# Attention block, expert-mixed Winograd convolutions and a selective state-space scan

A Trainium2 kernel in Tile, and a series of changes to it. Each change is traced through the code, then its result is given.

The kernel runs three stages over three batch items in the order `(2, 1, 0)`: an attention and MLP block, two rounds of transformed 3x3 convolutions, and a chunked state-space scan. In the last section the ScalarE writes decay factors into three PSUM tiles called `slots`, and the VectorE scans each of them into a state tile `hs` taken from `hsp` with three buffers. Column 0 of each state tile carries the state of the previous chunk, and column 0 of each slot is zero, so one scan of `CH + 1` columns starts from that state. `keep_order` chains the instructions of PE, VectorE, ScalarE and GpSimd in code order from `mark` onward. One further edge makes `last_write`, a vector instruction of the convolution section, follow the first scan.

## The inputs

The reference program's inputs, by name, type and shape:

~~~text
x: float32 [3, 256, 48, 48]
L0_conv_cv1_w: float32 [256, 256]
L0_conv_cv1_g: float32 [256]
L0_conv_cv1_b: float32 [256]
L0_conv_cv1_m: float32 [256]
L0_conv_cv1_v: float32 [256]
L0_conv_n1_g: float32 [2, 128]
L0_conv_n1_b: float32 [2, 128]
L0_conv_qkv_w: float32 [2, 384, 128]
L0_conv_qkv_b: float32 [2, 384]
L0_conv_proj_w: float32 [2, 128, 128]
L0_conv_proj_b: float32 [2, 128]
L0_conv_n2_g: float32 [2, 128]
L0_conv_n2_b: float32 [2, 128]
L0_conv_f1_w: float32 [2, 256, 128]
L0_conv_f1_b: float32 [2, 256]
L0_conv_f2_w: float32 [2, 128, 256]
L0_conv_f2_b: float32 [2, 128]
L0_conv_cv2_w: float32 [256, 512]
L0_conv_cv2_g: float32 [256]
L0_conv_cv2_b: float32 [256]
L0_conv_cv2_m: float32 [256]
L0_conv_cv2_v: float32 [256]
L1_conv_routing_ws: float32 [256, 8]
L1_conv_weight: float32 [8, 256, 256, 3, 3]
L2_conv_weight: float32 [256, 256, 3, 3]
L2_conv_bias: float32 [256]
L3_conv_norm_w: float32 [256]
L3_conv_norm_b: float32 [256]
L3_conv_in_proj_w: float32 [1024, 256]
L3_conv_conv_w: float32 [512, 1, 4]
L3_conv_conv_b: float32 [512]
L3_conv_x_proj_w: float32 [48, 512]
L3_conv_dt_proj_w: float32 [512, 16]
L3_conv_dt_proj_b: float32 [512]
L3_conv_A_log: float32 [512, 16]
L3_conv_D_param: float32 [512]
L3_conv_out_proj_w: float32 [256, 512]
~~~

## The kernel

This version passes the check below. Parts that the changes do not touch are left out, as marked.

~~~python
import numpy as np
from contextlib import ExitStack
import concourse.bass as bass
import concourse.tile as tile
from concourse import mybir
from concourse.masks import make_identity
from concourse._compat import with_exitstack
F32 = mybir.dt.float32
I32 = mybir.dt.int32
AF = mybir.ActivationFunctionType
ALU = mybir.AluOpType
AX = mybir.AxisListType
PSUM = bass.MemoryType.PSUM
P = 128
B = 3
HW = 48
N = HW * HW
CT = 2
NB = 2
HEADS = 4
HD = 32
SCALE = HD ** -0.5
CH = 384
NCH = N // CH
NT = N // P
TW = HW // 4
PW = TW + 1
HR = HW // 2
HN = HR * TW
TAPS = 9
EXPERTS = 8
DI = 4
DS = 16
DTR = 16
DCONV = 4
XH = CH + DCONV - 1
SUM_MIN, SUM_MAX = 1e-18, 1e18
SCH = [(c * 512, min(512, N - c * 512)) for c in range((N + 511) // 512)]
VEC_WIDTHS = [
# ... lines 40 to 46 left out
VEC_AT, NVEC = {}, 0
# ... lines 48 to 59 left out
ORDER = (2, 1, 0)
# ... lines 61 to 84 left out
):
    nc = tc.nc
    const = ctx.enter_context(tc.tile_pool(name="const", bufs=1))
    small = ctx.enter_context(tc.tile_pool(name="small", bufs=2))
    dram = ctx.enter_context(tc.tile_pool(name="dram", bufs=2, space=bass.MemoryType.DRAM))
    late_pools, last_pools = ExitStack(), ExitStack()
    def late_pool(name, bufs=1, stack=late_pools):
        return stack.enter_context(tc.tile_pool(name=name, bufs=bufs, side="right"))
    nc.scalar.preload_act_table_set("silu_and_others")
    vec = const.tile([P, NVEC], F32, name="vec")
    nc.sync.dma_start(vec, vecs)
    def v(name, i=0, n=1):
        at = VEC_AT[name] + i
        return vec[:, at : at + n]
    ident = const.tile([P, P], F32, name="ident")
    make_identity(nc, ident)
    gmat = const.tile([P, P], F32, name="gmat")
# ... lines 102 to 111 left out
    ones = const.tile([P, P], F32, name="ones")
    nc.gpsimd.memset(ones, 1.0)
    mean2 = const.tile([P, P], F32, name="mean2")
    nc.gpsimd.memset(mean2, 1.0 / (CT * P))
    mhalf = const.tile([P, 2], F32, name="mhalf")
    nc.gpsimd.memset(mhalf, -0.5)
    epst = const.tile([P, 1], F32, name="epst")
    nc.gpsimd.memset(epst, 1e-5)
    rwt = const.tile([P, CT, EXPERTS], F32, name="rwt")
    nc.sync.dma_start(rwt, rw.rearrange("(t p) e -> p t e", p=P))
    xs = {}
    ycat = [dram.tile([P, 3, N], F32, name=f"ycat{b}", bufs=1) for b in range(B)]
    xd = [dram.tile([P, CT, N], F32, name=f"xd{b}", bufs=1) for b in range(B)]
    norm3 = {}
    def rsqrt_eps(var, n):
        ve = small.tile([P, 2], F32, name="ve")
        nc.vector.tensor_scalar(ve[:, :n], var, 1e-5, None, ALU.add)
        r = small.tile([P, 2], F32, name="rstd")
        nc.gpsimd.tensor_tensor(r[:, :n], ve[:, :n], mhalf[:, :n], ALU.pow)
        return r[:, :n]
    def norm_steps(views, mat, psum, tag, stats=None, known=None):
        n = len(views)
        mv = known
        if known is None:
            mv = small.tile([P, 2, 2], F32, name="mv")
        for i, view in enumerate(views if known is None else ()):
            if stats is None:
                st = small.tile([P, NCH, 6], F32, name="bnst")
# ... lines 140 to 145 left out
        ps = psum.tile([P, 512], F32, tag=tag, name="ps_gm")
        nc.tensor.matmul(ps[:, :n], mat, mv[:, :n, 0], start=True, stop=True)
        gm = small.tile([P, 2], F32, name="gm")
        nc.vector.tensor_copy(gm[:, :n], ps[:, :n])
        d = small.tile([P, 2], F32, name="gd")
# ... lines 151 to 154 left out
        ps2 = psum.tile([P, 512], F32, tag=tag, name="ps_gv")
# ... lines 156 to 158 left out
    def at_once(steps):
        try:
            while True:
                next(steps)
        except StopIteration as end:
            return end.value
    def norm_stats(*args):
        return at_once(norm_steps(*args))
    def group_norm_steps(b, psum, tag, stats=None, known=None):
# ... lines 168 to 170 left out
        sc = small.tile([P, CT], F32, name="gsc", bufs=4)
        nc.vector.tensor_copy(sc, rstd)
        sh = small.tile([P, CT], F32, name="gsh", bufs=4)
        nc.vector.scalar_tensor_tensor(sh, gm, -1.0, rstd, ALU.mult, ALU.mult)
        return mv, sc, sh
    def group_norm(*args):
        return at_once(group_norm_steps(*args))
    def chunk(t, c):
        return t[:, c * CH : (c + 1) * CH]
    def exp_ln_tables():
        nc.scalar.preload_act_table_set("natural_log_exp_and_others")
    listed = nc.cur_bb.bb.instructions
# ... lines 183 to 185 left out
    def sixth(sc, sh):
        t = small.tile([P, 2, CT], F32, name="six", bufs=4)
        nc.vector.tensor_scalar(t[:, 0, :], sc, 1.0 / 6.0, None, ALU.mult)
        nc.vector.tensor_scalar(t[:, 1, :], sh, 1.0 / 6.0, None, ALU.mult)
        return t[:, 0, :], t[:, 1, :]
    def part_of_kernel(src, ct, dx):
        t = wst.tile([P, 3 * 256], F32, name="wconv")
        nc.sync.dma_start(t, src[ct * P : (ct + 1) * P, dx * 768 : (dx + 1) * 768])
        return t.rearrange("p (y o) -> p y o", y=3)
    def kernel_transform(u, ct):
        g0, g1, g2 = u[:, 0, :, ct, :], u[:, 1, :, ct, :], u[:, 2, :, ct, :]
        t = wst.tile([P, 3 * 256], F32, name="wconv").rearrange("p (y o) -> p y o", y=3)
# ... lines 198 to 203 left out
    def mixed(b, pool, shared=False):
        u = weights[b] = pool.tile([P, 6, 3, CT, 256], F32, name="u")
        for e in range(EXPERTS):
            for ct in range(CT):
                for dx in range(3):
# ... lines 209 to 211 left out
                    if shared and ct == CT - 1 and dx == 2:
                        flat = wt.rearrange("p y o -> p (y o)")
                        each = tmp.tile([P, P], F32, name="each")
# ... lines 215 to 235 left out
    def plain(pool):
        u = weights[B] = pool.tile([P, 6, 3, CT, 256], F32, name="u")
# ... lines 238 to 248 left out
    def input_transform(b, h, sc, sh):
        rows = HR + 2
        size = rows * PW
        t = pad.tile([P, 4, CT * size + 2], F32, name="xpad")
# ... lines 253 to 265 left out
        def column(j, at):
            return t[:, j, at : at + CT * size].rearrange("p (r c) -> p r c", c=PW)[:, :, :TW]
        d = [column(j, at) for j, at in ((3, 0), (0, 1), (1, 1), (2, 1), (3, 1), (0, 2))]
        vt = vp.tile([P, 6, CT, (HR + 2) * TW], F32, name="vt")
        o = [vt[:, i].rearrange("p t (r c) -> p (t r) c", c=TW) for i in range(6)]
        c = pad.tile([P, CT * rows, TW], F32, name="wc")
        e = pad.tile([P, CT * rows, TW], F32, name="we")
# ... lines 273 to 286 left out
    def routing(b, psum, tag, stats):
        mv, sc, sh = yield from group_norm_steps(b, psum, tag, stats)
        norms[b] = sixth(sc, sh)
        pooled = small.tile([P, CT], F32, name="pooled")
# ... lines 291 to 293 left out
        pr = psum.tile([P, 512], F32, tag=tag, name="ps_r")
        for ct in range(CT):
            pbc = small.tile([P, P], F32, name="pbc", bufs=1)
# ... lines 297 to 300 left out
        r = route[b] = const.tile([P, EXPERTS], F32, name=f"route{b}")
        nc.scalar.activation(r, pr[:, :EXPERTS], AF.Sigmoid)
    with ExitStack() as l0:
        wpool = l0.enter_context(tc.tile_pool(name="w0", bufs=1))
        fpool = l0.enter_context(tc.tile_pool(name="fpool", bufs=2))
        ypool = l0.enter_context(tc.tile_pool(name="ypool", bufs=3))
        curpools, cur = {}, {}
        for b in range(B):
            curpools[b] = l0.enter_context(ExitStack())
            pool = curpools[b].enter_context(tc.tile_pool(name=f"cur{b}", bufs=1))
            cur[b] = pool.tile([P, N], F32, name=f"cur{b}")
        early = l0.enter_context(ExitStack())
        epool = early.enter_context(tc.tile_pool(name="w0e", bufs=1))
        mean1 = wpool.tile([P, P], F32, name="mean1")
        nc.gpsimd.memset(mean1, 1.0 / P)
        w0a = epool.tile([P, W0_SPLIT], F32, name="w0a")
        w0b = wpool.tile([P, NW0 - W0_SPLIT], F32, name="w0b")
        pj = epool.tile([P, NB, P], F32, name="pj")
        def w(name, at, n):
            a = W0_AT[name] + at
            if a < W0_SPLIT:
                return w0a[:, a : a + n]
            return w0b[:, a - W0_SPLIT : a - W0_SPLIT + n]
        def batch_norm(pre):
            sc = const.tile([P, 2], F32, name=f"{pre}sc")
            r = rsqrt_eps(v(f"{pre}_v", 0, 2), 2)
            nc.vector.tensor_tensor(sc, r, v(f"{pre}_g", 0, 2), ALU.mult)
            sh = const.tile([P, 2], F32, name=f"{pre}sh")
# ... lines 329 to 333 left out
        with ExitStack() as p1:
            xin = p1.enter_context(tc.tile_pool(name="xin", bufs=2))
            y1p = p1.enter_context(tc.tile_pool(name="y1p", bufs=2))
            ps = p1.enter_context(tc.tile_pool(name="ps0", bufs=5, space=PSUM))
            def shifts(b, sh, bb):
                pb = ps.tile([P, 512], F32, tag="s", name="ps_b1")
# ... lines 340 to 347 left out
            for b in ORDER:
                xb = xin.tile([P, CT, N], F32, name="xb")
# ... lines 350 to 361 left out
                sh = small.tile([P, CT], F32, name="gsh", bufs=4)
                nc.vector.scalar_tensor_tensor(sh, gm, -1.0, rstd, ALU.mult, ALU.mult)
                ws = y1p.tile([P, CT, 256], F32, name="cv1s", bufs=2)
# ... lines 365 to 368 left out
                bb = small.tile([P, 2], F32, name="bb")
                y1 = y1p.tile([P, N], F32, name="y1")
                for c in range(NCH):
                    for m, dst in ((0, y1), (1, cur[b])):
                        pm = ps.tile([P, 512], F32, tag="s", name="ps_y")
# ... lines 374 to 387 left out
        pss = psums.enter_context(tc.tile_pool(name="pss", bufs=3, space=PSUM))
        psa = psums.enter_context(tc.tile_pool(name="psa", bufs=1, space=PSUM))
        psm = psums.enter_context(tc.tile_pool(name="psm", bufs=1, space=PSUM))
        def pair():
            return pss.tile([P, 2, 512], F32, tag="s", name="ps_s")
        def one():
            return psm.tile([P, 512], F32, tag="m", name="ps_m")
        def channel_norm(b, g, beta, stats=None):
            _, gm, rstd = yield from norm_steps([cur[b]], mean1, psm, "m", stats)
            sc = small.tile([P, 1], F32, name="csc", bufs=4)
            nc.vector.tensor_tensor(sc, rstd, g, ALU.mult)
            sh = small.tile([P, 1], F32, name="csh", bufs=4)
# ... lines 400 to 403 left out
        def mlp_weights(i, b, stats=None):
            sc, sh = yield from channel_norm(b, v("n2_g", i), v("n2_b", i), stats)
            wf = fpool.tile([P, 256], F32, name=f"wf{b}", bufs=1)
# ... lines 407 to 413 left out
            fb = fpool.tile([P, 2], F32, name=f"fb{b}", bufs=1)
            nc.vector.tensor_tensor(fb, pb[:, :2], v("f1_b", i * 2, 2), ALU.add)
            mlp[b] = wf, fb
        def hidden(b, c):
            wf, fb = mlp[b]
            f = fpool.tile([P, 2, CH], F32, name="f")
# ... lines 420 to 428 left out
        def add_back(i, b, c, f):
            pf = psa.tile([P, 512], F32, name="acc")
# ... lines 431 to 436 left out
        with ExitStack() as p2:
            vpool = p2.enter_context(tc.tile_pool(name="vpool", bufs=1))
            kpool = p2.enter_context(tc.tile_pool(name="kpool", bufs=2))
            ppool = p2.enter_context(tc.tile_pool(name="ppool", bufs=5))
            work = p2.enter_context(tc.tile_pool(name="work", bufs=2))
            if not exact:
                sums = vpool.tile([P, 3 * NB * len(SCH) * 16], F32, name="sums")
                nc.gpsimd.memset(sums, 1.0)
            for i in range(NB):
                wn, qkb = {}, {}
                def projection_weights(i, b, wn=wn, qkb=qkb):
                    wq = w("qkv", i * 384, 384)
                    sc, sh = at_once(channel_norm(b, v("n1_g", i), v("n1_b", i)))
                    t = wn[b] = work.tile([P, 384], F32, name=f"wn{b}", bufs=1)
                    nc.vector.tensor_scalar(t, wq, sc, None, ALU.mult)
                    pb = one()
                    if b < 2:
# ... lines 454 to 457 left out
                        bt = qkb[b] = small.tile([P, 3], F32, name=f"qkb{b}")
# ... lines 459 to 461 left out
                    else:
                        shb = work.tile([P, P], F32, name="shb", bufs=1)
                        nc.vector.tensor_scalar(shb, ones, sh, None, ALU.mult)
                        nc.tensor.matmul(pb[:, :384], shb, wq, start=True, stop=True)
                        vb = qkb[b] = work.tile([P, 384], F32, name="vb", bufs=1)
                        nc.sync.dma_start(vb, qkvb[i : i + 1, :].broadcast_to([P, 384]))
                        nc.vector.tensor_tensor(vb, pb[:, :384], vb, ALU.add)
                def key_steps(g):
                    kt = kpool.tile([P, N], F32, name="kt")
# ... lines 471 to 482 left out
                def keys(g):
                    return list(key_steps(g))[-1]
                def queries(g, at, n):
# ... lines 486 to 490 left out
                    q = work.tile([P, 512], F32, name="q", bufs=3)
# ... lines 492 to 502 left out
                def attention(kts):
                    jobs = [(g, c) for g in ORDER for c in range(len(SCH))]
                    def tiles(c, group):
                        n = SCH[c][1]
                        per = 512 // n
                        return [(group * per + j, slice(j * n, (j + 1) * n)) for j in range(per)]
                    def scores(job, kt, q, group):
                        g, c = job
                        n = SCH[c][1]
                        p = ppool.tile([P, HEADS, 512], F32, tag="p", name="pt")
# ... lines 513 to 533 left out
                    def strips(n):
                        return [slice(at, at + P) for at in range(0, n, P)]
# ... lines 536 to 544 left out
                    def take_sums(old):
                        n = old.n
                        t = work.tile([P, 512], F32, name="den", bufs=1)
# ... lines 548 to 552 left out
                    def slot(old):
                        g, c = old.job
                        k = ((i * 3 + g) * len(SCH) + c) * 16
                        return slice(k, k + old.n // HD)
                    def invert_sums(old):
# ... lines 558 to 560 left out
                        rows = dram.tile([HEADS, n], F32, name=f"inv{n}")
# ... lines 562 to 564 left out
                        old.rs = work.tile([P, 512], F32, name="rs")
# ... lines 566 to 570 left out
                    def normalise(old):
                        o = old.o[:, : old.n]
                        nc.vector.tensor_tensor(o, o, old.rs[:, : old.n], ALU.mult)
# ... lines 574 to 580 left out
                    def bank_of(k, name):
                        setattr(k, name, one())
                    def project_strip(old, cols):
                        column_tiles(old.pp, pj[:, i, :], old.o, cols)
# ... lines 585 to 596 left out
                    def take_query(job):
                        g = job.job[0]
                        q = job.q = work.tile([P, 512], F32, name="q", bufs=3)
# ... lines 600 to 603 left out
                    def accumulated(old):
                        old.o = work.tile([P, 512], F32, name="o", bufs=3)
                        nc.vector.tensor_copy(old.o[:, : old.n], old.acc[:, : old.n])
                    def count_chunk(b, c):
                        nc.vector.bn_stats(stats[b][:, c, :], chunk(cur[b], c))
                    def new_job(at):
                        k = Job()
                        k.job, k.n = jobs[at], SCH[jobs[at][1]][1]
                        k.groups = NT * k.n // 512
                        return k
                    def plan_of(at):
                        plan = {}
                        def put(group, f, *args):
                            plan.setdefault(group, []).append((f, args))
# ... lines 618 to 651 left out
                        if not last:
# ... lines 653 to 659 left out
                            put(7 if short else 16, take_query, nxt)
                        waiting.append(at)
                        return plan
                    known, waiting = {0: new_job(0)}, []
                    stats = {
                        b: work.tile([P, NCH, 6], F32, name=f"stats{b}", bufs=1) for b in (2, 1)
# ... lines 666 to 682 left out
                    for at, job in enumerate(jobs):
                        g, c = job
                        k = known[at]
                        k.part = work.tile([P, HEADS, 512], F32, name="part")
                        plan = plan_of(at)
                        for group in range(k.groups):
# ... lines 689 to 693 left out
                            if group == 0:
                                if old:
                                    accumulated(old)
                                k.acc = psa.tile([P, 512], F32, name="acc")
# ... lines 698 to 722 left out
                    old.rs = work.tile([P, 512], F32, name="rs")
# ... lines 724 to 736 left out
                def attend_exact(g, kt):
                    for nt in range(NT):
                        q = queries(g, nt * P, P)
                        acc = psa.tile([P, 512], F32, name="acc")
                        for h in range(HEADS):
                            r = slice(h * HD, (h + 1) * HD)
                            mx = small.tile([P, len(SCH)], F32, name="mx")
                            sm = small.tile([P, len(SCH)], F32, name="sm")
# ... lines 745 to 755 left out
                            nm = small.tile([P, 1], F32, name="nm")
                            nc.vector.tensor_reduce(nm, mx, AX.X, ALU.max, negate=True)
                            pr = ppool.tile([P, N], F32, tag="p", name="pr")
# ... lines 759 to 763 left out
                            tot = small.tile([P, 1], F32, name="tot")
# ... lines 765 to 767 left out
                            for m0 in range(0, NT, 4):
# ... lines 769 to 774 left out
                                ptb = work.tile([P, 4, P], F32, name="ptb")
# ... lines 776 to 782 left out
                        o = work.tile([P, 512], F32, name="o")
# ... lines 784 to 792 left out
                vt = vpool.tile([P, NT, 384], F32, name="vt")
# ... lines 794 to 836 left out
            if not exact:
                ext = small.tile([P, 2], F32, name="ext")
# ... lines 839 to 845 left out
        pss = l0.enter_context(tc.tile_pool(name="pss2", bufs=2, space=PSUM))
        psa = l0.enter_context(tc.tile_pool(name="psa2", bufs=3, space=PSUM))
        psm = l0.enter_context(tc.tile_pool(name="psm2", bufs=1, space=PSUM))
# ... lines 849 to 853 left out
        for b in ORDER:
            xs[b] = xpools[b].tile([P, CT, N], F32, name=f"x{b}")
        def parts(b, c):
            yc = ypool.tile([P, 3, CH], F32, name="yc")
            nc.scalar.dma_start(yc, ycat[b][:, :, c * CH : (c + 1) * CH])
            xc = ypool.tile([P, CT, CH], F32, name="xc")
# ... lines 860 to 878 left out
        def take_stats(b, c, stats):
            for m in range(2):
                nc.vector.bn_stats(stats[m][:, c, :], chunk(xs[b][:, m, :], c))
# ... lines 882 to 896 left out
        for n, b in enumerate(ORDER):
# ... lines 898 to 905 left out
            stats = [
                small.tile([P, NCH, 6], F32, name=f"xst{m}", bufs=2) for m in range(CT)
# ... lines 908 to 933 left out
    psg = ctx.enter_context(tc.tile_pool(name="psg", bufs=1, space=PSUM))
    rooms, w3v, chunks, stored = {}, {}, {}, set()
    def room(k, name):
        return rooms[name][k.at % len(rooms[name])]
# ... lines 938 to 949 left out
    def w3_rooms():
        block = upools[0].tile([P, 6, 3, CT, 256], F32, name="u")
# ... lines 952 to 959 left out
        pieces = [wst.tile([P, 3 * 256], F32, name="wconv") for _ in range(6)]
# ... lines 961 to 978 left out
    def x2_rooms():
        block = xpools[2].tile([P, CT, N], F32, name="x2").rearrange("p a b -> p (a b)")
        for name, t in divide(
            block, ("u", P, (DI, CH)), ("dtu", P, (DI, CH)), ("dt", P, (DI, CH))
        ):
            rooms[name] = [t]
    def tap_matrices(m):
        for k in range(DCONV):
            at = m * DCONV + k
            nc.scalar.activation(
                w3v["taps"][:, m, k, :], ident, AF.Copy, scale=w3v["convc"][:, at : at + 1]
            )
    def x1_rooms():
        block = xpools[1].tile([P, CT, N], F32, name="x1").rearrange("p a b -> p (a b)")
        for name, t in divide(
            block, ("bc0", P, (4, CH)), ("bc1", P, (4, CH)), ("sz", P, (DI, CH))
        ):
            rooms[name] = [t]
    def w(name, at, n):
        a = W3_AT[name] + at
        return w3v["w3sb"][:, a : a + n]
# ... lines 1000 to 1008 left out
        def __init__(self):
            self.second, self.y_out = {}, {}
    whole = [psg.tile([P, 512], F32, name=f"ps_g{j}") for j in range(2)]
# ... lines 1012 to 1026 left out
    def square_mean(k):
        for ct in range(CT):
            nc.tensor.matmul(
                bank[1], mean2, k.sq[:, ct, :], start=ct == 0, stop=ct == CT - 1
            )
    def centre(k):
        for ct in range(CT):
            nc.scalar.copy(k.xg[:, ct, :], bank[ct])
        k.sq = room(k, "sq")
        nc.scalar.activation(k.sq, k.xg, AF.Square)
    def inverse_root(k):
        var = bank[1]
        nc.scalar.activation(var, var, AF.Ln, bias=epst)
        nc.scalar.activation(var, var, AF.Exp, scale=-0.5)
    def normalise(k):
        rs = bank[1].unsqueeze(1).broadcast_to([P, CT, CH])
        nc.vector.tensor_tensor(k.xg, k.xg, rs, ALU.mult)
    def tokens(k):
# ... lines 1045 to 1047 left out
        else:
            nc.scalar.copy(xn[:, :, : DCONV - 1], k.before.xn[:, :, CH:])
        for ct in range(CT):
            nc.scalar.activation(
# ... lines 1052 to 1054 left out
    def project_x(k, m):
        for ct in range(CT):
            nc.tensor.matmul(
                whole[m % 2][:, :XH], w3v["winx"][:, ct, m * P : (m + 1) * P], k.xn[:, ct, :],
                start=ct == 0, stop=ct == CT - 1,
            )
    def take_x(k, m):
        nc.scalar.copy(w3v["xi"][:, m % 3, :], whole[m % 2][:, :XH])
    def taps(k, m):
        for tap in range(DCONV):
            nc.tensor.matmul(
                bank[m % 2], w3v["taps"][:, m, tap, :], w3v["xi"][:, m % 3, tap : tap + CH],
                start=tap == 0, stop=tap == DCONV - 1,
            )
    def take_u(k, m):
        if m == 0:
            k.u = room(k, "u")
        nc.scalar.activation(
            k.u[:, m, :], bank[m % 2], AF.Identity, bias=v("conv_b", m)
        )
    def silu(t):
        nc.scalar.activation(t, t, AF.Silu)
        exp_ln_tables()
    def project_u(k):
        for m in range(DI):
            nc.tensor.matmul(
                bank[0][:96], w("x", m * 96, 96), k.u[:, m, :],
                start=m == 0, stop=m == DI - 1,
            )
    def take_dbc(k):
        dbc = k.dbc = room(k, "dbc")
        nc.scalar.activation(
            dbc, bank[0][:96], AF.Identity, bias=ident[:96, DTR : DTR + 1]
        )
        bcd = dram.tile([2, DS, CH], F32, name="bcd")
        k.bc = []
        for j in range(2):
            nc.sync.dma_start(bcd[j], dbc[32 * (j + 1) : 32 * (j + 1) + DS, :])
            t = room(k, f"bc{j}")
            for i in range(4):
                src = bcd[j].rearrange("(g i) n -> i g n", i=4)[i : i + 1]
                nc.sync.dma_start(t[32 * i : 32 * i + 32], src.broadcast_to([32, 4, CH]))
            k.bc.append(t)
        k.dt = room(k, "dt")
        k.dtu = room(k, "dtu")
# ... lines 1100 to 1106 left out
    def softplus(k, m0):
        both = k.dt[:, m0 : m0 + 2, :]
        for j in range(2):
            nc.scalar.activation(k.dt[:, m0 + j, :], bank[j], AF.Abs)
        nc.scalar.activation(both, both, AF.Exp, scale=-1.0)
        nc.scalar.activation(both, both, AF.Ln, bias=1.0)
    spread_tiles = []
    def keep_busy(src, times):
        for i in range(times if spread_tiles else 0):
            nc.tensor.matmul(
                spread_tiles[-1][:, i % 2, CH:], ident, src, start=True, stop=True
            )
    def take_dt(k, m0):
        for j in range(2):
            m, pdt = m0 + j, bank[j]
            nc.vector.scalar_tensor_tensor(pdt, pdt, 0.0, k.dt[:, m, :], ALU.max, ALU.add)
            nc.vector.tensor_tensor(k.dtu[:, m, :], pdt, k.u[:, m, :], ALU.mult)
            keep_busy(k.dtu[:, m, :P], 3)
    def keep_dt(k, m0):
        for j in range(2):
            nc.scalar.copy(k.dt[:, m0 + j, :], bank[j])
        if m0 == 0:
            k.dtd, k.dtud = {}, {}
        d = k.dtd[m0] = dram.tile([P, 2, CH], F32, name=f"dtd{m0}")
        nc.sync.dma_start(d, k.dt[:, m0 : m0 + 2, :])
        d = k.dtud[m0] = dram.tile([3 * P // 4, 2, CH], F32, name=f"dtud{m0}")
        nc.sync.dma_start(d, k.dtu[P // 4 :, m0 : m0 + 2, :])
    def project_z(k, m, j):
        for ct in range(CT):
            nc.tensor.matmul(
                bank[j], w("in", ct * 512 + m * P, P), k.xn[:, ct, DCONV - 1 :],
                start=ct == 0, stop=ct == CT - 1,
            )
    def take_z(k, m, j):
        if m == 0:
            k.sz = room(k, "sz")
        nc.scalar.copy(k.sz[:, m, :], bank[j])
    def project_y(k, mo, lo=0, hi=DI, into=None):
        if lo == 0:
            k.y_out[mo] = bank[mo] if into is None else into
            nc.tensor.matmul(k.y_out[mo], ident, k.ot[:, mo, :], start=True, stop=False)
        for m in range(lo, hi):
            nc.tensor.matmul(
                k.y_out[mo], w("out", m * 256 + mo * P, P), k.sz[:, m, :],
                start=False, stop=m == DI - 1,
            )
    def residual(k):
        k.ot = room(k, "ot")
        nc.sync.dma_start(k.ot, xd[k.b][:, :, k.c * CH : (k.c + 1) * CH])
    def store(k, mo, copy=nc.scalar.copy):
        copy(k.ot[:, mo, :], k.y_out[mo])
        nc.sync.dma_start(
            out[k.b, mo * P : (mo + 1) * P, k.c * CH : (k.c + 1) * CH], k.ot[:, mo, :]
        )
    BEGIN, MID, DONE, LATE, PE_ = range(5)
# ... lines 1162 to 1198 left out
    after = [
        (0, MID, 0, lambda k: k.at and take_z(k, 2, 0)),
        (0, MID, 0, lambda k: k.at and take_z(k, 3, 1)),
        (2, MID, -1, residual),
        (4, BEGIN, -1, lambda k: project_y(k, 0, 0, DI, lent[0])),
        (5, DONE, -1, lambda k: store(k, 0)),
        (7, PE_, -1, lambda k: project_y(k, 1)),
# ... lines 1206 to 1217 left out
    def run(at, j, place):
        for when, where, rel, stage in after + plan + gating + last_of_all:
            if (when, where) == (j, place) and 0 <= at + rel < len(todo):
                stage(chunks[at + rel])
    def last_tokens():
        a, c = rooms["ot"]
        return (
            (0, 0, 192, a.rearrange("p t n -> p (t n)")),
            (0, 192, HN, c[:, 0, :]),
            (1, 0, 96, c[:, 1, :]),
            (1, 96, HN, rooms["sq"][0].rearrange("p t n -> p (t n)")),
        )
    def copy_tokens(ct, lo, hi, t):
        nc.scalar.copy(
            t.rearrange("p (n j) -> p j n", j=4),
            xs[ORDER[-1]][:, ct, :].rearrange("p (j n) -> p j n", j=4)[
                :, :, HN + lo : HN + hi
            ],
        )
    def store_copied(ct, lo, hi, t):
        nc.sync.dma_start(xd[ORDER[-1]][:, ct, 4 * (HN + lo) : 4 * (HN + hi)], t)
# ... lines 1239 to 1254 left out
    def early_preparation():
# ... lines 1256 to 1308 left out
        project_u(k)
# ... lines 1310 to 1329 left out
    with ExitStack() as l1:
        upools[1] = l1.enter_context(tc.tile_pool(name="up1", bufs=1))
        tmp = l1.enter_context(tc.tile_pool(name="tmp", bufs=2))
        ps = l1.enter_context(tc.tile_pool(name="ps1", bufs=5, space=PSUM))
        pss = l1.enter_context(tc.tile_pool(name="ps1s", bufs=1, space=PSUM))
        def products(u, vt, m, i):
            pc = ps.tile([P, 512], F32, tag="c", name="ps_c")
# ... lines 1337 to 1345 left out
        def output(b, h, m, u, vt, bias):
# ... lines 1347 to 1349 left out
            for i, j in ((1, 3), (4, 5)):
                pa, pb = products(u, vt, m, i), products(u, vt, m, j)
                cb = tmp.tile([P, HN], F32, name="cb")
                nc.scalar.copy(cb, pb)
                add = tmp.tile([P, HN], F32, name=f"add{i}")
                tt(add, pa, cb, ALU.add)
                sub = tmp.tile([P, HN], F32, name=f"sub{i}")
                tt(sub, pa, cb, ALU.subtract)
                sums += [add, sub]
            p, q, r, s = sums
            for k, (minus, more, f) in enumerate(((p, r, 1.0), (q, s, 2.0), (p, r, 4.0), (q, s, 8.0))):
                if bias is None:
                    tt(xj[:, k], xj[:, k], minus, ALU.subtract)
# ... lines 1363 to 1368 left out
        beside = {0: mixed(1, upools[1], True), 1: mixed(0, upools[0], True), 2: plain(upools[1])}
        halves = [(k, h) for k in range(len(units)) for h in range(2)]
        def moments(b):
            mv = small.tile([P, 2, 2], F32, name="mv")
            less = small.tile([P, CT], F32, name="lessm")
            waste = pad.tile([P, 4, CT * (HR + 2) * PW + 2], F32, name="xpad")
# ... lines 1375 to 1388 left out
        def last_norm(b):
            mv = small.tile([P, 2, 2], F32, name="mv")
            for ct in range(CT):
                st = small.tile([P, NCH, 6], F32, name="bnst")
# ... lines 1393 to 1396 left out
            ps = psy.tile([P, 512], F32, name="ps_y")
            nc.tensor.matmul(ps[:, :CT], gmat, mv[:, :, 0], start=True, stop=True)
            yield
            gm = small.tile([P, 2], F32, name="gm")
            nc.vector.tensor_copy(gm, ps[:, :CT])
            d = small.tile([P, 2], F32, name="gd")
# ... lines 1403 to 1406 left out
            ps = psy.tile([P, 512], F32, name="ps_y")
            nc.tensor.matmul(ps[:, :CT], gmat, d, start=True, stop=True)
            yield
            ve = small.tile([P, 2], F32, name="ve")
            nc.vector.tensor_scalar(ve, ps[:, :CT], 1e-5, None, ALU.add)
            yield
            r = small.tile([P, 2], F32, name="rstd")
            nc.gpsimd.tensor_tensor(r, ve, mhalf, ALU.pow)
            yield
            keep = const.tile([P, 2, CT], F32, name=f"norm3{b}")
# ... lines 1417 to 1420 left out
        def next_norm(layer, b):
            last = layer and b == ORDER[-1]
            known = None if last else moments(b)
            for _ in range(9):
                yield
            if last:
                yield from last_norm(b)
                return
            _, sc, sh = yield from group_norm_steps(b, pss, "s", known=known)
            if layer == 0:
                norms[b] = sixth(sc, sh)
            else:
                keep = const.tile([P, 2, CT], F32, name=f"norm3{b}")
                nc.vector.tensor_copy(keep[:, 0, :], sc)
                nc.vector.tensor_copy(keep[:, 1, :], sh)
                norm3[b] = keep[:, 0, :], keep[:, 1, :]
        def transformed(n):
            k, h = halves[n]
            return input_transform(units[k][1], h, *norms[units[k][1]])
        early = early_preparation()
        at_unit = 0
        def between():
            next(pending, None)
            if at_unit >= 4:
                next(early, None)
        def store_tokens(b, h):
            t = pad.tile([P, 4, CT * (HR + 2) * PW + 2], F32, name="xpad")
            t = t.rearrange("p j n -> p (j n)")
            t = t[:, : CT * 4 * HN].rearrange("p (t n) -> p t n", t=CT)
            for ct in range(CT):
                nc.scalar.copy(
                    t[:, ct, :].rearrange("p (n j) -> p j n", j=4),
                    xs[b][:, ct, :].rearrange("p (j n) -> p j n", j=4)[
# ... lines 1454 to 1459 left out
        behind, pending = None, iter(())
        for n, (k, h) in enumerate(halves):
            layer, b = units[k]
            at_unit = k
            if k == 3 and h == 0:
                w3_rooms()
                w3_loads()
            ahead = transformed(n + 1) if n + 1 < len(halves) else None
            u = weights[B if layer else b]
            for m in range(2):
                output(b, h, m, u, vt, v("l2_bias", 0, 2) if layer else None)
                for _ in range(13):
                    next(beside.get(k, iter(())), None)
                if (b, h, m) == (ORDER[-1], 1, 0) and layer:
                    for ct, lo, hi, t in last_tokens()[:2]:
                        copy_tokens(ct, lo, hi, t)
                        store_copied(ct, lo, hi, t)
                if m == 0 and behind is not None:
                    store_tokens(*behind)
                    behind = None
            vt = ahead
            if layer:
                behind = b, h
            if h == 1:
                for _ in pending:
                    pass
                pending = next_norm(layer, b)
                next(pending)
        last_write = next(i for i in reversed(listed) if i.engine == mybir.EngineType.DVE)
        for _ in range(9):
            next(pending)
        for _ in early:
            pass
    last_pools.close()
    with ExitStack() as l3:
        wp = l3.enter_context(tc.tile_pool(name="w3", bufs=1, reuse_waits="tile"))
        def banks(name):
            return l3.enter_context(
                tc.tile_pool(name=name, bufs=1, space=PSUM, reuse_waits="tile")
            )
        psr, psd, psy, pse = (banks(name) for name in ("psr", "psd", "psy", "pse"))
        scn = l3.enter_context(tc.tile_pool(name="scn", bufs=2, reuse_waits="tile"))
        hsp = l3.enter_context(tc.tile_pool(name="hsp", bufs=3, reuse_waits="tile"))
        hcp = l3.enter_context(tc.tile_pool(name="hcp", bufs=2, reuse_waits="tile"))
        for name in ("u", "dtu", "bc0", "bc1", "sz"):
            rooms[name].append(wp.tile([P, 4, CH], F32, name=name))
        amat, rep, zero = w3v["amat"], w3v["rep"], w3v["zero"]
        fold = rep[:, 0, :]
        diag = wp.tile([P, DI, P], F32, name="diag")
        def diagonal(m):
            nc.scalar.activation(diag[:, m, :], ident, AF.Copy, scale=v("D", m))
        def spread(k, m):
            dtr = scn.tile([P, 4, CH], F32, name="dtr")
            dtur = scn.tile([P, 2, 4 + CH], F32, name="dtur")[:, :, 2 : 2 + CH]
# ... lines 1514 to 1519 left out
        def spread_second(k, m):
            t = scn.tile([P, 4 + CH], F32, name="dtuq", bufs=1)[:, 2 : 2 + CH]
            for i in range(4):
                r = slice(32 * i, 32 * i + 32)
                nc.sync.dma_start(t[r], k.dtud[m & 2][:32, m & 1, :])
            k.second[m] = t
        def spread_pe(k, m):
            t = psr.tile([P, 2, 512], F32, name="ps_r")
# ... lines 1528 to 1535 left out
            spread_tiles[:] = [t]
        steps = [(at, m, h) for at in range(len(todo)) for m in range(DI) for h in range(2)]
        tiles = {}
        state = {}
# ... lines 1540 to 1542 left out
        slots = [
            pool.tile([P, 512], F32, name=f"ps_da{i}") for i, pool in enumerate((pse, psd, psd))
        ]
        def states(s):
            if s not in tiles:
                t = hsp.tile([P, 2, 4, CH + 4], F32, name="hs")
                tiles[s] = t[:, :, :, 1 : CH + 2]
            return tiles[s]
        def b_rows(s, lo, hi, nq=2):
            at, m, h = steps[s]
            rows = chunks[at].bc[0][:, 2 * h + lo : 2 * h + hi, :]
            return rows.unsqueeze(2).broadcast_to([P, hi - lo, nq, CH])
        def fill_upper(s, lo, hi, nq=2):
            k = chunks[steps[s][0]]
            nc.vector.tensor_tensor(
                states(s)[:, lo:hi, 0:nq, 1:],
                k.ps[:, 0:nq, :CH].unsqueeze(1).broadcast_to([P, hi - lo, nq, CH]),
                b_rows(s, lo, hi, nq), ALU.mult,
            )
        def fill(s):
            at, m, h = steps[s]
            if h == 0:
                fill_upper(s, 0, 2)
                if s:
                    fill_upper(s + 1, 0, 1, 1 if m == DI - 1 else 2)
            else:
                fill_upper(s, 1, 2, 1)
                lo = 0 if m == DI - 1 else 1
                nc.gpsimd.tensor_tensor(
                    states(s)[:, lo:2, 1, 1:],
                    chunks[at].second[m].unsqueeze(1).broadcast_to([P, 2 - lo, CH]),
                    chunks[at].bc[0][:, 2 + lo : 4, :], ALU.mult,
                )
            nc.gpsimd.tensor_tensor(
                states(s)[:, :, 2:4, 1:],
                chunks[at].rows[m][1].unsqueeze(1).broadcast_to([P, 2, 2, CH]),
                b_rows(s, 0, 2), ALU.mult,
            )
        def first_states(s):
            at, m, h = steps[s]
            src = zero if chunks[at].c == 0 else state[m, h]
            nc.scalar.copy(states(s)[:, :, :, 0], src.rearrange("p (g q) -> p g q", g=2))
        def last_states(s):
            at, m, h = steps[s]
            if chunks[at].c < NCH - 1:
                n = 8 * (2 * m + h)
                t = state[m, h] = gmat[:, n : n + 8]
                nc.scalar.copy(t.rearrange("p (g q) -> p g q", g=2), tiles[s][:, :, :, CH])
        def decay(n):
            s, part = divmod(n, 8)
            if s >= len(steps):
                return
            at, m, h = steps[s]
            g, q = parts_of_step[part]
            col = (m * 4 + 2 * h + g) * 4 + q
            nc.scalar.activation(
                slots[n % 3][:, 1 : CH + 1], chunks[at].rows[m][0][:, q, :], AF.Exp,
                scale=amat[:, col : col + 1],
            )
        def scan(s, part):
            g, q = parts_of_step[part]
            b = tiles[s][:, g, q, :]
            nc.vector.tensor_tensor_scan(
                b, slots[(8 * s + part) % 3][:, : CH + 1], b, 0.0, ALU.mult, ALU.add
            )
        def times_c(s):
            at, m, h = steps[s]
            cb = chunks[at].bc[1][:, 2 * h : 2 * h + 2, :].unsqueeze(2)
            hc = hcp.tile([P, 2, 4, CH], F32, name="hc")
            if s == len(steps) - 1:
                for g in range(2):
                    nc.vector.tensor_tensor(
# ... lines 1615 to 1623 left out
        def add_states(s):
# ... lines 1625 to 1627 left out
            if h == 0:
                k.y_ps = psy.tile([P, 512], F32, name="ps_y")
# ... lines 1630 to 1638 left out
        def gate(at, m):
            k = chunks[at]
            nc.vector.tensor_tensor(k.sz[:, m, :], k.y_ps[:, :CH], k.sz[:, m, :], ALU.mult)
        mark = listed[-1]
        last = len(todo) - 1
        end = len(steps) - 1
        late = last_tokens()
        late_copies = [late[2], (1, 96, 192, late[3][3][:, :384]), (1, 192, HN, late[3][3][:, 384:])]
        k = chunks[0]
        spread_tiles[:] = [psr.tile([P, 2, 512], F32, name="ps_r")]
        first_states(0)
        fill(0)
        for n, t in enumerate(slots):
            nc.scalar.copy(t[:, :1], zero[:, :1])
            decay(n)
        for s, (at, m, h) in enumerate(steps):
            if m == 0 and h == 1 and at + 2 <= last:
                fetch(at + 2)
            for part in range(8):
# ... lines 1658 to 1669 left out
                if s == end and part == 3:
                    gate(at, DI - 2)
                    for mo in range(2):
                        project_y(chunks[at], mo, 2, DI - 1)
                if s == end - 1 and part == 0:
                    residual(chunks[at])
                if part == 0 and h == 0:
                    c, n = (at, m + 1) if m + 1 < DI else (at + 1, 0)
                    if c <= last:
                        rows = getattr(chunks[c], "rows", {})
                        chunks[c].rows = {**rows, n: spread(chunks[c], n)}
                if part == 0 and h == 1 and s + 1 < len(steps):
                    spread_second(chunks[steps[s + 1][0]], steps[s + 1][1])
                if part == 4 and s + 1 < len(steps):
                    first_states(s + 1)
                if s == 0:
                    if part == 0:
                        scanned = next(
                            i for i in reversed(listed) if i.engine == mybir.EngineType.DVE
                        )
                        tc.add_manual_dep(
                            last_write, scanned.name,
                            mybir.DependencyInfo(
                                mybir.DependencyClass.NoSync, mybir.DependencyReason.DATA
                            ),
                            reason="order",
                        )
                    if part == 1:
                        fill_upper(1, 0, 1)
                    if part in (1, 3, 4, 6):
                        next(pending)
                    if part in (0, 2, 4):
                        ct, lo, hi, t = late_copies[part // 2]
# ... lines 1703 to 1706 left out
                if s == 1:
                    if part % 2 == 0:
                        diagonal(part // 2)
                    if part == 1:
                        next(pending)
                if part % 4 == 0:
                    run(at, j, BEGIN)
# ... lines 1714 to 1721 left out
                if part == 3:
                    run(at, j, PE_)
            if s + 1 < len(steps):
                fill(s + 1)
            if s == 0:
                next(pending)
            last_states(s)
            times_c(s)
            run(at, 4 * m + 2 * h + 1, PE_)
            if s >= 1:
                add_states(s - 1)
            if h == 0 and s + 2 < len(steps):
                spread_pe(chunks[steps[s + 2][0]], steps[s + 2][1])
        k = chunks[last]
        add_states(end)
        gate(*steps[end][:2])
        for mo in range(2):
            project_y(k, mo, DI - 1, DI)
        for mo in range(2):
            store(k, mo, (nc.scalar.copy, nc.vector.tensor_copy)[mo])
        keep_order(tc, listed, mark)
    late_pools.close()
def keep_order(tc, listed, mark):
    engines = (
        mybir.EngineType.PE, mybir.EngineType.DVE, mybir.EngineType.Activation,
        mybir.EngineType.Pool,
    )
    before = {}
    start = next(i for i in reversed(range(len(listed))) if listed[i] is mark)
    for ins in reversed(listed[: start + 1]):
        if ins.engine == mybir.EngineType.Activation:
            before[ins.engine] = ins.name
            break
    for ins in listed[start + 1 :]:
        e = ins.engine
        if e not in engines:
            continue
        if e in before:
            tc.add_manual_dep(
                ins, before[e],
                mybir.DependencyInfo(mybir.DependencyClass.NoSync, mybir.DependencyReason.DATA),
                reason="order",
            )
        before[e] = ins.name
def net_kernel(tc, *args):
    with tc.tile_pool(name="flag", bufs=1) as pool:
        flag = pool.tile([1, 1], I32, name="flag")
        net(tc, *args, flag, False)
        bad = tc.nc.values_load(flag[:1, :1])
        with tc.If(bad > 0):
            net(tc, *args, None, True)
def _columns(a):
    return np.asarray(a).reshape(-1, P).T
def _rows(a):
    a = np.asarray(a)
    return a.reshape(-1, P, a.shape[1]).transpose(1, 0, 2).reshape(P, -1)
def _layout(i):
    l0 = {k[len("L0_conv_"):]: np.asarray(a) for k, a in i.items() if k.startswith("L0_conv_")}
    l3 = {k[len("L3_conv_"):]: np.asarray(a) for k, a in i.items() if k.startswith("L3_conv_")}
    cols = {k: _columns(l0[k]) for k, _ in VEC_WIDTHS if k in l0}
    cols["l2_bias"] = _columns(i["L2_conv_bias"])
    cols["norm_w"], cols["norm_b"] = _columns(l3["norm_w"]), _columns(l3["norm_b"])
    cols["conv_b"] = _columns(l3["conv_b"])
    cols["D"] = _columns(l3["D_param"])
    cols["A_log"] = (
        l3["A_log"].reshape(DI, 4, 32, 4, 4).transpose(4, 2, 0, 3, 1).reshape(P, DI * DS)
    )
    vecs = np.concatenate([cols[k] for k, _ in VEC_WIDTHS], 1)
# ... lines 1790 to 1795 left out
    }
    xp = np.zeros((DI * P, 3, 32), np.float32)
    xp[:, :, :DS] = l3["x_proj_w"].T.reshape(DI * P, 3, DS)
    w3 = {
        "in": _rows(l3["in_proj_w"][DI * P :].T),
        "x": _rows(xp.reshape(DI * P, 96)),
        "out": _rows(l3["out_proj_w"].T),
    }
    return {
# ... lines 1805 to 1812 left out
        "w3": np.concatenate([w3[k] for k, _ in W3_WIDTHS], 1),
        "w3x": l3["in_proj_w"][: DI * P].T,
        "convw": l3["conv_w"].reshape(DI, P, DCONV).transpose(1, 0, 2).reshape(P, -1),
        "dtw": np.concatenate([l3["dt_proj_w"].T, l3["dt_proj_b"][None]]),
    }
def kernel(**inputs):
# ... lines 1819 to 1822 left out
    for name, a in _layout(inputs).items():
        a = np.ascontiguousarray(a)
        arrays[f"in_{name}"] = a
        args.append(
            nc.dram_tensor(f"in_{name}", a.shape, mybir.dt.from_np(a.dtype), kind="ExternalInput").ap()
        )
    args.append(nc.dram_tensor("out_y", (B, CT * P, N), F32, kind="ExternalOutput").ap())
# ... lines 1830 to 1834 left out
~~~

## The check

Each version is built for the chip and then run in the instruction-level simulator with its race detector on. The run must end, and the outputs must be finite and agree with the reference within bounds. A version can fail by a data race (a PSUM bank conflict among them), a semaphore race, a deadlock, NaN or inf, wrong values, a read of memory that it has not written, or a refusal by the build. The simulator fills memory that was never written with NaN and refuses most reads of bytes that still belong to an earlier tile. Tile gives a tile its slot at its first write; tiles of one tag take their slots in the order in which the code first writes them, while other ready work may be reordered; a deadlock over slots is found when the kernel is built.

## Change 1, to the kernel above

~~~diff
--- before.py
+++ after.py
@@ -1491,6 +1491,7 @@
         for _ in early:
             pass
     last_pools.close()
+    closing = len(listed)
     with ExitStack() as l3:
         wp = l3.enter_context(tc.tile_pool(name="w3", bufs=1, reuse_waits="tile"))
         def banks(name):
@@ -1541,8 +1542,10 @@
                 (3, 0, 0): 3, (3, 0, 1): 3, (3, 0, 2): 2}
         parts_of_step = [(g, q) for a in range(2) for g in range(2) for q in (2 * a, 2 * a + 1)]
         slots = [
-            pool.tile([P, 512], F32, name=f"ps_da{i}") for i, pool in enumerate((pse, psd, psd))
+            pool.tile([P, 512], F32, name=f"ps_da{i}") for i, pool in enumerate((psd, psd, pse))
         ]
+        for t in slots:
+            nc.vector.memset(t[:, :1], 0.0)
         def states(s):
             if s not in tiles:
                 t = hsp.tile([P, 2, 4, CH + 4], F32, name="hs")
@@ -1563,8 +1566,7 @@
             at, m, h = steps[s]
             if h == 0:
                 fill_upper(s, 0, 2)
-                if s:
-                    fill_upper(s + 1, 0, 1, 1 if m == DI - 1 else 2)
+                fill_upper(s + 1, 0, 1, 1 if m == DI - 1 else 2)
             else:
                 fill_upper(s, 1, 2, 1)
                 lo = 0 if m == DI - 1 else 1
@@ -1640,6 +1642,7 @@
             k = chunks[at]
             nc.vector.tensor_tensor(k.sz[:, m, :], k.y_ps[:, :CH], k.sz[:, m, :], ALU.mult)
         mark = listed[-1]
+        ahead = [i for i in listed[closing:] if i.engine == mybir.EngineType.DVE]
         last = len(todo) - 1
         end = len(steps) - 1
         late = last_tokens()
@@ -1648,8 +1651,7 @@
         spread_tiles[:] = [psr.tile([P, 2, 512], F32, name="ps_r")]
         first_states(0)
         fill(0)
-        for n, t in enumerate(slots):
-            nc.scalar.copy(t[:, :1], zero[:, :1])
+        for n in range(3):
             decay(n)
         for s, (at, m, h) in enumerate(steps):
             if m == 0 and h == 1 and at + 2 <= last:
@@ -1683,19 +1685,6 @@
                 if part == 4 and s + 1 < len(steps):
                     first_states(s + 1)
                 if s == 0:
-                    if part == 0:
-                        scanned = next(
-                            i for i in reversed(listed) if i.engine == mybir.EngineType.DVE
-                        )
-                        tc.add_manual_dep(
-                            last_write, scanned.name,
-                            mybir.DependencyInfo(
-                                mybir.DependencyClass.NoSync, mybir.DependencyReason.DATA
-                            ),
-                            reason="order",
-                        )
-                    if part == 1:
-                        fill_upper(1, 0, 1)
                     if part in (1, 3, 4, 6):
                         next(pending)
                     if part in (0, 2, 4):
~~~

The change zeroes column 0 of the `slots` with vector memsets at creation, takes them from `psd`, `psd`, `pse`, moves the `fill_upper` for step 1 into `fill(0)`, and drops the `last_write` dependency. Two things are to be checked: whether the memsets can get their PSUM banks without a cycle of waits, and whether the vector order without that dependency lets `last_norm` and the first `scan` both proceed.

`psg` holds 2 PSUM banks, `ps1` 5 and `ps1s` 1. The section then opens `psr` with 2, `psd` with 2, `psy` with 1 and `pse` with 1, the same six. Each memset is its tile's first write, so it waits for `l1` accesses to its bank. That wait closes a circle only if an `l1` instruction waits for this section. In `add_manual_dep` the first argument waits, as `ins, before[e],` shows; the only printed edge of that kind, `last_write, scanned.name,`, is deleted. The memsets stand before `mark`, outside the vector chain, and get their banks. Their zeros last, because `decay` writes only `1 : CH + 1`.

After `mark` the vector chain holds both fills, then the scans with the steps of `last_norm` among them. `fill_upper(1, 0, 1, 2)` reads the same `k.ps` and `bc[0]` as the fill before it and takes the second of three `hs` buffers; with `m == 0` it covers what the deleted call covered. The first scan needs the memset, `decay(0)`, `first_states(0)` and `fill(0)`. `last_norm` needs `xs[0]`, whose writers wait for no scan. Both proceed.

Verdict: it passes the check.

Result: the version passed the check.

## Change 2, to the kernel above

~~~diff
--- before.py
+++ after.py
@@ -1306,6 +1306,7 @@
         while 1 not in norm3 or (1, 1) not in stored:
             yield
         x1_rooms()
+        exp_ln_tables()
         project_u(k)
         yield
         take_dbc(k)
@@ -1648,8 +1649,7 @@
         spread_tiles[:] = [psr.tile([P, 2, 512], F32, name="ps_r")]
         first_states(0)
         fill(0)
-        for n, t in enumerate(slots):
-            nc.scalar.copy(t[:, :1], zero[:, :1])
+        for n in range(3):
             decay(n)
         for s, (at, m, h) in enumerate(steps):
             if m == 0 and h == 1 and at + 2 <= last:
~~~

The change calls `exp_ln_tables` before `project_u(k)` in `early_preparation` and removes the copies that zero column 0 of each tile in `slots`. Two things are to be checked: whether every element of `slots[...][:, : CH + 1]` is written before `scan` reads it, and whether the table set loaded by the new call serves every activation up to the next load.

`scan` reads `slots[(8 * s + part) % 3][:, : CH + 1]`, which is columns 0 to 384. `decay` writes `slots[n % 3][:, 1 : CH + 1]`, columns 1 to 384. The removed copies were the only writers of column 0. `slots[0]` is `ps_da0` from `pse`, the last of four pools that take 2, 2, 1 and 1 banks where `ps1` had 5 and `ps1s` 1, so it lies on the `ps1s` bank. The last tiles there are the `ps_gm` and `ps_gv` of `group_norm_steps(b, pss, "s", known=known)`. The first scan therefore reads a column of `ps_da0` that still belongs to `ps_gv`.

`slots[1]` and `slots[2]` have the same hole, but parts 1 and 2 of step 0 read them later. A chip would not be harmed by a finite leftover: column 0 is multiplied by the initial `0.0` before the carried state is added.

The new load is not what fails. Its set holds exp and ln for `softplus`, and the Trainium skill's page "ScalarE: Activation LUTs" puts identity and abs in every set.

Verdict: it reads memory that it has not written, or goes out of bounds.

Result: the version read memory that it had not written, or went out of bounds.

~~~text
RuntimeError: Attempt to read data for psum tensor ps_da0_14433 (id: 1466) accessed memory that's potentially conflicting with
  - ps_gv_14143 (line 155, id: 1452)
~~~

## Change 3, on top of change 1

~~~diff
--- before.py
+++ after.py
@@ -1494,11 +1494,10 @@
     closing = len(listed)
     with ExitStack() as l3:
         wp = l3.enter_context(tc.tile_pool(name="w3", bufs=1, reuse_waits="tile"))
-        def banks(name):
-            return l3.enter_context(
-                tc.tile_pool(name=name, bufs=1, space=PSUM, reuse_waits="tile")
-            )
-        psr, psd, psy, pse = (banks(name) for name in ("psr", "psd", "psy", "pse"))
+        psr = l3.enter_context(tc.tile_pool(name="psr", bufs=1, space=PSUM))
+        psd = l3.enter_context(tc.tile_pool(name="psd", bufs=1, space=PSUM))
+        psy = l3.enter_context(tc.tile_pool(name="psy", bufs=1, space=PSUM))
+        pse = l3.enter_context(tc.tile_pool(name="pse", bufs=1, space=PSUM))
         scn = l3.enter_context(tc.tile_pool(name="scn", bufs=2, reuse_waits="tile"))
         hsp = l3.enter_context(tc.tile_pool(name="hsp", bufs=3, reuse_waits="tile"))
         hcp = l3.enter_context(tc.tile_pool(name="hcp", bufs=2, reuse_waits="tile"))
~~~

The change opens the PSUM pools `psr`, `psd`, `psy` and `pse` directly, without `reuse_waits="tile"`. Two things are to be checked: whether the first writes to these pools still wait for every `ps1` and `ps1s` access to the same banks, and whether the waits under the default setting form no cycle with the order that `keep_order` and `last_norm` impose.

`for _ in pending:` and `for _ in early:` both run inside `with ExitStack() as l1`, so every access to the five `ps1` banks and the one `ps1s` bank is traced before `psr` opens. The one generator left is `last_norm`, which takes its PSUM tiles from `psy`. The new pools need 2, 2, 1 and 1 banks, exactly those six. The bare form of `tile_pool` is the one that opened `ps1`, `ps1s` and `psg` over banks of the closed `l0` pools. A bank's release depends on all accessors of its tile, so the memsets on `psd` and `pse` and the first writes to `psr` and `psy` follow every one.

Those waits lead from this section back to `l1`. `keep_order` adds edges only to instructions in `listed[start + 1 :]`, each pointing to an earlier one, and the version it starts from has no edge from `last_write`. In `psy`, `last_norm` reads its two tiles with `nc.vector.tensor_copy(gm, ps[:, :CT])` and `nc.vector.tensor_scalar(ve, ps[:, :CT], 1e-5, None, ALU.add)`, each needing the matmul before it and earlier vector instructions, and no later one. Nothing in `l1` waits forward, so no circle closes.

Verdict: it passes the check.

Result: the version passed the check.
